# A change to a kernel

A Trainium2 kernel in raw Bass. Each change is traced through the code before it is run; then its result is given, and at the end why.

## The inputs

From the reference program:

~~~python
kernel_name = 'mk_gnn_resnorm_d4_gnn_r8_3fb17f'
~~~

The reference program's inputs, by name, type and shape:

~~~text
x: float32 [6250, 64]
src: int32 [206250]
dst: int32 [206250]
edge_attr_64: float32 [206250, 64]
L0_gnn_M_W: float32 [64, 128]
L0_gnn_M_b: float32 [64]
L0_gnn_U_W: float32 [64, 128]
L0_gnn_U_b: float32 [64]
L1_gnn_W1: float32 [64, 32]
L1_gnn_b1: float32 [32]
L1_gnn_W2: float32 [32, 64]
L1_gnn_b2: float32 [64]
L2_gnn_W_node: float32 [64, 64]
L2_gnn_W_edge: float32 [64, 64]
L2_gnn_attn_query: float32 [4, 16]
L2_gnn_attn_key: float32 [4, 16]
L2_gnn_attn_edge: float32 [4, 16]
L2_gnn_bias: float32 [64]
L3_gnn_W1: float32 [64, 64]
L3_gnn_b1: float32 [64]
L3_gnn_gamma1: float32 [64]
L3_gnn_beta1: float32 [64]
L3_gnn_W2: float32 [64, 64]
L3_gnn_b2: float32 [64]
L3_gnn_gamma2: float32 [64]
L3_gnn_beta2: float32 [64]
~~~

## The kernel

This version passes the check below. Parts that the changes do not touch are left out, as marked.

~~~python
import concourse.bass as bass
from concourse import mybir
from contextlib import ExitStack
F32 = mybir.dt.float32
BF16 = mybir.dt.bfloat16
F16 = mybir.dt.float16
F8 = mybir.dt.float8e4
I32 = mybir.dt.int32
ALU = mybir.AluOpType
ACT = mybir.ActivationFunctionType
AX = mybir.AxisListType.X
P = 125
D = 64
HEADS = 4
# ... lines 15 to 20 stand in the diff
PAIRS = U // 2
EPS = 1e-5
WIN = 5
STEP = 25
WIN_EDGES = 2 * P
WINS = P // WIN
PEAK = 16384.0
MAX_COUNT = 15
ABUFS = 5
HIST_CHUNKS = 21
FIRST_BLOCK = 24
FLAG_AT = 0.5
HC = 10
HSTEPS = 8
AW = HD + 1
ROW2 = HEADS * AW
def gnn_kernel(nc, a, out):
    N, E = a["x"].shape[0], a["src"].shape[0]
    B, J = N // P, E // P
    CHUNKS = J // U
    WGROUPS = N // (WIN * P)
    ITER = CHUNKS // BUFS
    ABLOCKS = CHUNKS - FIRST_BLOCK
    assert ABLOCKS >= B and HIST_CHUNKS % BUFS == 0 and FIRST_BLOCK % BUFS == 0 and HIST_CHUNKS * HSTEPS * HC >= J and WINS * WIN == P
    assert B * P == N and J * P == E and CHUNKS * U == J and ITER * BUFS == CHUNKS
    ctx = ExitStack()
    with ctx:
# ... lines 48 to 50 left out
        def S(name):
            if name not in sems:
                sems[name] = ctx.enter_context(nc.semaphore(name))
            return sems[name]
        def dram(name, shape):
            return nc.dram_tensor(name, shape, F32, kind="Internal").ap()
        adjacency = nc.dram_tensor("adjacency", [ABLOCKS, P, B * P // 2], BF16, kind="Internal").ap()
        SEGS = P // STEP
        WROWS = E // P * SEGS + 2 * SEGS
        FILLERS = (WROWS // SEGS + 1) * P - STEP - E
        assert SEGS * STEP == P and FILLERS % SEGS == 0
        records = dram("records", [E + FILLERS, 2])
        wide_records = dram("wide_records", [WROWS, 2 * P])
        start_node = nc.dram_tensor("start_node", [N, 1], I32, kind="Internal").ap()
        tables = [dram(f"table{r}", [N, w]) for r, w in enumerate((D, 32, 32, ROW2, D, D))]
        sums = [dram(f"sums{r}", [E, w]) for r, w in enumerate((D, 32, 32, ROW2 + HEADS, D, D))]
        query_table = dram("query_table", [N, HEADS])
        query_start = dram("query_start", [E + N, HEADS])
        srcI = sb("srcI", [P, J + BUFS * U], I32)
        keep = sb("keep", [P, J])
        edge_logit = sb("edge_logit", [P, J, HEADS])
        big = sb("big", [P, J * HEADS])
        spare = sb("spare", [128, N])
        cross_sel = spare[0:P, :]
        X = sb("X", [P, B, D])
        Tflat = sb("Tflat", [P, B * (D + 2 * HEADS)])
        Zflat = sb("Zflat", [P, B * (ROW2 + HEADS)])
        tmpf = sb("tmpf", [P, B * (ROW2 + HEADS + 1)])
        idx = [sb(f"idx{k}", [P, U], I32) for k in range(BUFS)]
        gath_all = sb("gath_all", [P, BUFS * U * ROW2])
        gath = [gath_all[:, k * U * ROW2:(k + 1) * U * ROW2] for k in range(BUFS)]
        keepc = sb("keepc", [P, U])
        factor = sb("factor", [P, ROW2 * (U + 1)])
        values = sb("values", [P, ROW2 * (U + 1)])
# ... lines 85 to 98 stand in the diff
        WU = sb("WU", [128, D])
        WN = sb("WN", [128, 2 * (D + 2 * HEADS)])
        W11 = sb("W11", [128, D])
        W12 = sb("W12", [128, 128])
        W31 = sb("W31", [128, 128])
        W32 = sb("W32", [128, 128])
        w_edge2, w_node2, wtmp = prep[:, 384:384 + D], prep[:, 448:448 + D], prep[:, 512:512 + D]
        attn = prep[:, 576:576 + 3 * D].rearrange("p (m n) -> p m n", m=3)
        bias = sb("bias", [P, 11, D])
# ... lines 108 to 112 left out
        endI = sb("endI", [P, B], I32)
        startnI = sb("startnI", [P, B], I32)
        startI = sb("startI", [P, B], I32)
        firstI = sb("firstI", [P, 2], I32)
        nextI = sb("nextI", [P, 2], I32)
        edge_ends = sb("edge_ends", [P, 4])
# ... lines 119 to 122 left out
        winI = sb("winI", [P, 2, WGROUPS], I32)
        keys_all = sb("keys_all", [P, BUFS * WINS * 4])
        keys_of = [keys_all[:, k * WINS * 4:(k + 1) * WINS * 4].rearrange("p (w c) -> p w c", w=WINS) for k in range(BUFS)]
# ... lines 126 to 128 left out
        flagI = sb("flagI", [P, 1], I32)
# ... lines 130 to 141 left out
        hotP, hotB = [], []
        for n in range(2):
            hotP.append(big[:, o:o + HC * P // 2].bitcast(BF16).rearrange("p (j n) -> p j n", j=HC))
            o += HC * P // 2
            hotB.append(big[:, o:o + HC * B // 2].bitcast(BF16).rearrange("p (j n) -> p j n", j=HC))
            o += HC * B // 2
        assert o <= J * HEADS and HC % 2 == 0 and HSTEPS % 2 == 0
        XZ = big[:, 0:B * 2 * D].rearrange("p (b f) -> p b f", b=B)
        query = big[:, :].rearrange("p (j h) -> p j h", h=HEADS)
        dstI = Zflat[:, 0:J].bitcast(I32)
        JH = HIST_CHUNKS * HSTEPS * HC
        dstF = Zflat[:, JH:JH + J]
        node_half = Zflat[:, 0:JH].bitcast(BF16)
        pnode, bnode = node_half[:, 0:JH], node_half[:, JH:2 * JH]
        RAW = 4 * P
        raw = [t[:, n * RAW:(n + 1) * RAW].rearrange("p (c j v) -> p c j v", c=2, j=P)
# ... lines 158 to 164 stand in the diff
        junk = tmpf[:, 0:AB4].bitcast(F8)[:, 0:B * P].rearrange("p (b d) -> p b d", b=B)
        WK = WIN * B + P
        HOTS = 8
        winhot = [Tflat[:, n * WK:(n + 1) * WK].bitcast(BF16) for n in range(HOTS + 1)]
        assert BUFS * AB4 <= N and (HOTS + 1) * WK <= B * (D + 2 * HEADS) and WINS % HOTS == 1
        abuf_space = [values[:, 0:AB4], factor[:, 0:AB4], runs[:, 0:AB4], gath_all[:, 0:AB4], gath_all[:, AB4:2 * AB4]]
# ... lines 171 to 173 left out
        PARTS = {D: 2, 32: 3}
# ... lines 175 to 177 left out
        ps = ctx.enter_context(nc.psum_tensor("ps", [128, 8, BANK], F32))
# ... lines 179 to 194 left out
        def units(src, kind):
            if kind == "pair":
                return [src[:, 2 * u:2 * u + 2, :].rearrange("p b f -> p (b f)") for u in range(B // 2)]
            return [src[:, u, :] for u in range(B)]
        T64, T32, T72 = v3(Tflat, D), v3(Tflat, 32), v3(Tflat, D + 2 * HEADS)
        tmp64 = v3(tmpf, D)
        LINEARS = {
            "message": (units(X, "pair"), WG, 128),
            "update": (units(XZ, "one"), WU, D),
            "gcn11": (units(X, "pair"), W11, D),
            "gcn12": (units(tmp64, "pair"), W12, 128),
            "attend": (units(X, "pair"), WN, 2 * (D + 2 * HEADS)),
            "gcn31": (units(tmp64, "pair"), W31, 128),
            "gcn32": (units(tmp64, "pair"), W32, 128),
        }
        ORDER = list(LINEARS)
        group_base, g0 = {}, 0
        for name in ORDER:
            group_base[name] = g0
            g0 += -(-len(LINEARS[name][0]) // GROUP)
        def groups(name):
            us = LINEARS[name][0]
# ... lines 217 to 223 stand in the diff
        def pair_bank(p):
            return 7 if p == PAIRS_W - 1 else 4 + p % 3
        block = ctx.enter_context(nc.Block())
        @block.sync
        def _(sp):
# ... lines 229 to 246 stand in the diff
                    (WN[lo:hi, 72 * h:72 * h + D], a["L2_gnn_W_node"]),
                    (W31[lo:hi, lo:hi], a["L3_gnn_W1"]),
                    (W32[lo:hi, lo:hi], a["L3_gnn_W2"]),
                    (w_edge2[lo:hi, :], a["L2_gnn_W_edge"]),
                    (w_node2[lo:hi, :], a["L2_gnn_W_node"]),
                ):
                    load(dst, src, "loaded_w")
                    n += 1
            load(srcU[:, :], a["L0_gnn_U_W"], "loaded_w")
# ... lines 256 to 266 stand in the diff
                 keys_of[0][0:FILLERS // SEGS, 0:SEGS, 0:2], "records")
            def store_table(r, src):
                sp.wait_ge(PS("table_ready", r), seq(r) + 1)
                sp.dma_start(tables[r].rearrange("(b p) f -> p b f", p=P), src).then_inc(PS("table", r), 16)
            def gcn_loads(r, src):
                with sp.If(dense[0] == 1):
                    sp.wait_ge(S("parts_ready"), seq(r) + 1)
                    with sp.Fori(0, B // ABUFS) as i:
                        for k in range(ABUFS):
                            sp.wait_ge(S("a_used"), i * ABUFS + (seq(r) * B + k + 1))
                            sp.dma_start(pairs_of_bytes(abuf_space[k]),
                                         adjacency[bass.ds(i * ABUFS + k, 1), :, :].rearrange("a p n -> (a p) n")).then_inc(S(f"a{k}"), 16)
                with sp.Else():
                    store_table(r, src)
            store_table(0, T64)
            sp.wait_ge(S("zeros_ready"), 1)
            query_flat = query_start[0:E, :].rearrange("(p j) h -> p (j h)", p=P)
            for lo, hi in ((0, N), (N, J * HEADS)):
                sp.dma_start(query_flat[:, lo:hi], spare[0:P, 0:hi - lo]).then_inc(S("query_zero"), 16)
            edges = a["edge_attr_64"].rearrange("(p j) f -> p j f", p=P)
            def load_edges(i, k):
                sp.wait_ge(S("xt_turned"), (i * BUFS + k) * 2 + 2)
                sp.dma_start(chunk3(xe[k % BUFS], D), edges[:, bass.ds(i * (BUFS * U) + k * U, U), :]).then_inc(S(f"xe{k % BUFS}"), 16)
            with sp.Fori(0, HIST_CHUNKS // BUFS) as i:
# ... lines 291 to 293 left out
            sp.wait_ge(S("starts_ready"), 1)
            sp.dma_start(start_node.rearrange("(b p) a -> p b a", p=P), startnI[:, :].unsqueeze(2), allow_slow_non_contiguous=True).then_inc(S("starts_put"), 16)
            sp.wait_ge(S("starts_put"), 16)
            sp.dma_start(winI[:, 0, :].unsqueeze(2), start_node.rearrange("(g p d) a -> p g (d a)", g=WGROUPS, p=P)[:, :, 0:1],
                         allow_slow_non_contiguous=True).then_inc(S("starts_back"), 16)
            with sp.Fori(HIST_CHUNKS // BUFS, ITER - 1) as i:
# ... lines 300 to 303 left out
            sp.wait_ge(S("xe0"), 16 * ITER)
            sp.sem_inc(S("xe0"), 16)
            sp.wait_ge(S("flag_ready"), 1)
# ... lines 307 to 309 left out
            sp.wait_ge(S("table_ready"), 2)
            sp.dma_start(tables[3].rearrange("(b p) f -> p b f", p=P), T72[:, :, 0:ROW2]).then_inc(S("table"), 16)
            sp.dma_start(query_table.rearrange("(b p) f -> p b f", p=P), T72[:, :, ROW2:ROW2 + HEADS]).then_inc(S("query_table"), 16)
            sp.wait_ge(S("query_put"), 16 * B)
            sp.dma_start(big[:, :], query_start[0:E, :].rearrange("(p j) h -> p (j h)", p=P)).then_inc(S("query_back"), 16)
            gcn_loads(4, T64)
            gcn_loads(5, T64)
            sp.wait_ge(S("result"), 1)
            sp.dma_start(out.rearrange("(b p) f -> p b f", p=P), X[:, :, :]).then_inc(S("out"), 16)
            sp.wait_ge(S("out"), 16)
        @block.gpsimd
        def _(g):
            g.memset(ident[:, :], 0.0).then_inc(S("pool_const"), 1)
            g.memset(ones[:, :], 1.0).then_inc(S("pool_const"), 1)
            g.iota(iotaP[:, :], pattern=[[1, P]], base=0, channel_multiplier=0, allow_small_or_imprecise_dtypes=True).then_inc(S("pool_const"), 1)
            g.iota(iotaB[:, :], pattern=[[1, B]], base=0, channel_multiplier=0, allow_small_or_imprecise_dtypes=True).then_inc(S("pool_const"), 1)
            g.iota(node_no[:, :], pattern=[[P, B]], base=0, channel_multiplier=1, allow_small_or_imprecise_dtypes=True).then_inc(S("pool_const"), 1)
            g.iota(iotaW[:, :], pattern=[[1, WIN * B]], base=0, channel_multiplier=0, allow_small_or_imprecise_dtypes=True).then_inc(S("pool_const"), 1)
            g.iota(win_off[:, :], pattern=[[WIN * B, P]], base=0, channel_multiplier=0, allow_small_or_imprecise_dtypes=True).then_inc(S("pool_const"), 1)
            g.memset(shift4[:, :], 0.0).then_inc(S("pool_const"), 1)
            g.wait_ge(S("pool_const"), 8)
            g.affine_select(out=ident[:, :], in_=ident[:, :], compare_op=ALU.not_equal, fill=1.0, base=0,
                            pattern=[[-1, 128]], channel_multiplier=1).then_inc(S("pool_const"), 1)
            g.affine_select(out=tri[:, :], in_=ones[:, :], compare_op=ALU.is_gt, fill=0.0, base=0,
                            pattern=[[1, P]], channel_multiplier=-1).then_inc(S("pool_const"), 1)
            g.affine_select(out=tri_incl[:, :], in_=ones[:, :], compare_op=ALU.is_ge, fill=0.0, base=0,
                            pattern=[[1, P]], channel_multiplier=-1).then_inc(S("pool_const"), 1)
            g.affine_select(out=shift4[:, :], in_=shift4[:, :], compare_op=ALU.not_equal, fill=1.0, base=1 - WIN,
                            pattern=[[-1, P]], channel_multiplier=1).then_inc(S("pool_const"), 1)
            def gather(dst, table, index, sem):
# ... lines 340 to 349 left out
            def gather_chunks(r, w, r0, lo, hi):
                with g.Fori(lo, hi) as i:
# ... lines 352 to 364 left out
            def node_gather(r):
# ... lines 366 to 368 left out
                g.wait_ge(PS("z_free", r), seq(r) + 1)
                for b in range(B):
                    gather(v3(Zflat, w)[:, b, :], sums[r], endI[:, b:b + 1], PS("nodes_gathered", r))
            for r in range(6):
                if r == 3:
# ... lines 374 to 377 left out
                                             in_=T72[:, b, ROW2:ROW2 + HEADS], in_offset=None).then_inc(S("query_put"), 16)
                    g.wait_ge(S("query_table"), 16)
                    gather(w0[:, :], query_table, firstI[:, 0:1], S("query_first"))
                if r in GCN_NO:
                    with g.If(dense == 0):
                        edge_pass(r)
# ... lines 384 to 394 stand in the diff
        def _(pe):
            def linear(name):
                _, w, ncol = LINEARS[name]
                gs, base = groups(name), group_base[name]
# ... lines 399 to 419 stand in the diff
                w = CORRW[r]
                per = min(8, BANK // w)
                pe.wait_ge(PS("cross_in", r), seq(r) + 1)
                for b in range(B):
                    last = pe.matmul(ps[0:P, b // per, (b % per) * w:(b % per + 1) * w], cross_sel[:, b * P:(b + 1) * P], rhs,
                                     start=True, stop=True)
                last.then_inc(PS("cross_out", r), 1)
            def gcn_products(r, rhs):
                w = PASSW[r]
                with pe.If(dense == 1):
                    pe.wait_ge(S("peak_in"), seq(r) + 1)
                    pe.matmul(ps[0:P, 7, 0:P], ones[:, :], tmpf[:, 0:P], start=True, stop=True).then_inc(S("peak_out"), 1)
                    pe.wait_ge(S("parts_ready"), seq(r) + 1)
                    with pe.Fori(0, B // ABUFS) as i:
                        for k in range(ABUFS):
# ... lines 435 to 437 left out
                            for b in range(B):
                                last = pe.matmul(ps[0:P, k, 0:PARTS[w] * w], abuf[k][:, b, :],
                                                 parts(w)[:, b, :, :].rearrange("p t f -> p (t f)"), start=(b == 0), stop=(b == B - 1))
                            last.then_inc(S("a_used"), 1)
                with pe.Else():
                    crossing(r, rhs)
# ... lines 444 to 455 stand in the diff
            pe.sem_inc(S("xt_turned"), 2 * BUFS)
            pe.sem_inc(S("a_used"), ABUFS)
            def turn_edges(i, k, h):
                q = (i * BUFS + k) * 2 + h
                if h == 0:
                    pe.wait_ge(S(f"xe{k % BUFS}"), (i + k // BUFS) * 16 + 16)
                pe.wait_ge(S("xt_copied"), q + 1)
                for u in HALVES[h]:
                    v = u - HALVES[h][0]
                    last = pe.transpose(ps[:, v // 4, (v % 4) * P:(v % 4 + 1) * P], xe[k % BUFS][:, u * 2 * D:(u + 1) * 2 * D], ident[0:P, 0:P])
                last.then_inc(S("xt_turned"), 1)
            def edge_products(i, k, h):
# ... lines 468 to 470 left out
                for u in HALVES[h]:
                    v = u - HALVES[h][0]
                    last = pe.matmul(ps[0:P, 2 + v // 3, (v % 3) * 136:(v % 3 + 1) * 136], xT[:, u, :], WE[:, :], start=True, stop=True)
                last.then_inc(S("edge_done"), 1)
            def hist(i, k, parts):
                for part in parts:
                    pe.wait_ge(S("hot_ready"), (i * BUFS + k) * HSTEPS + (part + 1))
                    for j in range(HC):
                        last = pe.matmul(ps[0:P, 7, 0:B], hotP[part % 2][:, j, :], hotB[part % 2][:, j, :], start=False, stop=False, skip_group_check=True)
                    last.then_inc(S("hot_used"), 1)
            def windows(i, k, ws):
                for w in ws:
                    at = (i * BUFS - (FIRST_BLOCK - k)) * WINS + w
                    pair = (i * BUFS - (FIRST_BLOCK - k)) * PAIRS_W + w // 2
                    pe.wait_ge(S("winhot"), at + 1)
# ... lines 486 to 489 left out
                    for c in range(2):
                        last = pe.matmul(ps[0:P, bank, WIN * B * (w % 2):WIN * B * (w % 2 + 1)],
                                         hb[:, 2 * WIN * B + c * P:2 * WIN * B + (c + 1) * P],
                                         hb[:, c * WIN * B:(c + 1) * WIN * B], start=(c == 0), stop=(c == 1))
                    last.then_inc(S("win_done"), 1)
            def no_side(i, k, part):
                pass
            def turn_windows():
                pe.wait_ge(S("windows_gathered"), 16 * 2 * WGROUPS)
                for n in range(WGROUPS):
                    if n >= 3:
                        pe.wait_ge(S("keys_taken"), n - 2)
                    for m in range(4):
                        last = pe.transpose(ps[0:P, 4 + n % 3, m * P:(m + 1) * P], raw[n][:, m // 2, :, m % 2], ident[0:P, 0:P])
                    last.then_inc(S("windows_turned"), 1)
# ... lines 505 to 529 left out
            linear("update")
            linear("gcn11")
            gcn_products(1, chunk3(rows, 32)[:, U - 1, :])
            gcn_products(2, chunk3(rows, 32)[:, U - 1, :])
            linear("gcn12")
            linear("attend")
            pe.wait_ge(S("diag_ready"), 1)
            for m in range(6):
                last = pe.matmul(ps[0:P, m // 4, (m % 4) * P:(m % 4 + 1) * P], ones[:, :], v3(tmpf, P, 6)[:, m, :],
                                 start=True, stop=True)
            last.then_inc(S("diag_out"), 1)
            crossing(3, bnd[:, :])
            gcn_products(4, chunk3(rows, D)[:, U - 1, :])
            linear("gcn31")
# ... lines 544 to 546 left out
            linear("gcn32")
            column_sums(2)
            column_sums(3)
        @block.scalar
        def _(act):
            def linear(name):
                base = group_base[name]
# ... lines 554 to 563 stand in the diff
                act.wait_ge(S("root_in"), root_n[0])
                act.activation(rs_out[:, 0:w], rs_in[:, 0:w], ACT.Sqrt).then_inc(S("root_out"), 1)
            def expand(r, c, w):
                act.wait_ge(PS("keepc_ready", r), c + (seq(r) * CHUNKS + 1))
                act.copy(run3(factor, w)[:, :, 1:U + 1],
                         keepc[:, :].unsqueeze(1).to_broadcast([P, w, U])).then_inc(PS("factor_ready", r), 1)
            def store_rows(r, i, k, w):
# ... lines 571 to 576 left out
                if full > w:
                    act.copy(v[:, :, w:full], mrun[:, :, 1:U + 1].rearrange("p h j -> p j h")).then_inc(S("rows_max"), 1)
                    act.wait_ge(S("rows_max"), c + 1)
                act.copy(v[:, :, 0:w], run3(runs, w)[:, :, 1:U + 1].rearrange("p f j -> p j f")).then_inc(PS("rows_ready", r), 1)
# ... lines 581 to 589 left out
            linear("message")
            def copy_turned(i, k, h):
# ... lines 592 to 594 left out
                n, at = len(HALVES[h]), HALVES[h][0]
                act.copy(xT[:, at:at + 4, :], ps[:, 0, 0:4 * P].rearrange("p (u n) -> p u n", n=P))
                act.copy(xT[:, at + 4:at + n, :], ps[:, 1, 0:(n - 4) * P].rearrange("p (u n) -> p u n", n=P)).then_inc(S("xt_copied"), 1)
# ... lines 598 to 601 left out
            def copy_windows(i, k, pairs):
                at = (i * BUFS - (FIRST_BLOCK - k)) * WINS
                if 0 in pairs:
                    act.wait_ge(S(f"block_stored{k}"), (i - (FIRST_BLOCK // BUFS - 1)) * 16)
                for p in pairs:
                    n = min(2, WINS - 2 * p)
                    act.wait_ge(S("win_done"), at + (2 * p + n + HOTS))
# ... lines 609 to 612 left out
            def check_counts(i, k, part):
                pairs = WIN_PAIRS[part]
                lo, hi = pairs[0] * 2 * WIN, min((pairs[-1] + 1) * 2, WINS) * WIN
# ... lines 616 to 620 left out
            act.wait_ge(S("records"), 32)
            for n in range(SEGS):
                act.dma_start(wide_records.rearrange("(m s) f -> m s f", s=SEGS)[:, n, :],
                              records[n * STEP:n * STEP + WROWS // SEGS * P, :].rearrange("(m j) v -> m (j v)", j=P)).then_inc(S("wide_records"), 16)
# ... lines 625 to 654 left out
            act.copy(XZ[:, :, 0:D], X[:, :, :]).then_inc(S("xz_x"), 1)
# ... lines 656 to 667 left out
            with act.Fori(0, ITER) as i:
                for k in range(BUFS):
# ... lines 670 to 673 left out
                    act.copy(run3(factor, ROW2).rearrange("p (h e) j -> p h e j", h=HEADS)[:, :, :, 1:U + 1],
                             expo[:, 0, :, :].unsqueeze(2).to_broadcast([P, HEADS, AW, U])).then_inc(S("factor_ready"), 1)
# ... lines 676 to 679 left out
            act.activation(Tflat[:, 0:2 * B * HEADS], Tflat[:, 0:2 * B * HEADS], ACT.Exp).then_inc(S("nexp_out"), 1)
            root()
            for r in (4, 5):
# ... lines 683 to 687 left out
                linear("gcn31" if r == 4 else "gcn32")
# ... lines 689 to 691 left out
        def _(dve):
            done = [0]
            def do(ins):
                done[0] += 1
                ins.then_inc(S("dve"), 1)
                dve.wait_ge(S("dve"), done[0])
            def tell(name, n=1):
                dve.sem_inc(S(name), n)
            TT, TS, STT, CP = dve.tensor_tensor, dve.tensor_scalar, dve.scalar_tensor_tensor, dve.tensor_copy
            def over(t, w):
# ... lines 702 to 762 stand in the diff
                dve.wait_ge(S("lin_taken"), group_base[name] + n + 1)
            def product(name, op):
                ncol = LINEARS[name][2]
                per = 2 if len(LINEARS[name][0]) < B else 1
# ... lines 767 to 773 stand in the diff
                tell("root_in")
                roots[0] += 1
                dve.wait_ge(S("root_out"), roots[0])
                y, z = nt[:, 2, 0:w], nt[:, 3, 0:w]
                do(dve.reciprocal(y, rs_out[:, 0:w]))
                do(TT(z, y, y, ALU.mult))
                do(TT(z, z, rs_in[:, 0:w], ALU.mult))
                do(TS(z, z, -0.5, 1.5, ALU.mult, ALU.add))
                do(TT(t, y, z, ALU.mult))
            roots = [0]
            def layer_norm():
                m, v = nt[:, 0, 0:B], nt[:, 1, 0:B]
                do(dve.tensor_reduce(m, X[:, :, :], AX, ALU.add))
                do(TS(m, m, 1.0 / D, None, ALU.mult))
                do(TT(X[:, :, :], X[:, :, :], over(m, D), ALU.subtract))
                do(TT(tmp64, X[:, :, :], X[:, :, :], ALU.mult))
                do(dve.tensor_reduce(v, tmp64, AX, ALU.add))
                do(TS(v, v, 1.0 / D, EPS, ALU.mult, ALU.add))
                rsqrt(v)
                do(TT(X[:, :, :], X[:, :, :], over(v, D), ALU.mult))
            def copy_keep(r, i, k):
                TS(keepc[:, :], keep[:, bass.ds(i * (BUFS * U) + k * U, U)], 1.0, None, ALU.mult).then_inc(PS("keepc_ready", r), 1)
            def first_indices():
                for k in range(BUFS):
                    CP(idx[k][:, :], srcI[:, k * U:(k + 1) * U]).then_inc(S("idx_ready"), 1)
                dve.wait_ge(S("idx_ready"), BUFS)
            def next_indices(r, i, k):
                TS(idx[k][:, :], srcI[:, bass.ds(i * (BUFS * U) + (BUFS + k) * U, U)], 1, None, ALU.mult).then_inc(PS("idx_ready", r), 1)
            def scan(r, c, w):
# ... lines 803 to 809 left out
                CP(run3(values, w)[:, :, 0:1], run3(runs, w)[:, :, U:U + 1]).then_inc(PS("carried", r), 1)
# ... lines 811 to 823 left out
            def gcn_sums(r, table):
# ... lines 825 to 827 left out
                with dve.If(dense[0] == 1):
# ... lines 829 to 845 left out
                    with dve.Fori(0, B // ABUFS) as i:
                        for k in range(ABUFS):
# ... lines 848 to 851 left out
                            dve.tensor_reduce(part, ps[0:P, k, 0:PARTS[w] * w].rearrange("p (t f) -> p f t", t=PARTS[w]), AX, ALU.add).then_inc(S("a_taken"), 1)
                            dve.wait_ge(S("a_taken"), n + (ABUFS + 1))
                            at = bass.ds(i * ABUFS + k, 1)
                            STT(z[:, at, :].rearrange("p a f -> p (a f)"), part, back, table[:, at, :].rearrange("p a f -> p (a f)"),
# ... lines 856 to 859 left out
                with dve.Else():
                    tell("table_ready_gcn")
                    do(dve.memset(values[:, :], 0.0))
                    do(dve.memset(factor[:, :], 0.0))
                    with dve.Fori(0, ITER) as i:
                        for k in range(BUFS):
# ... lines 866 to 868 left out
                            CP(run3(values, w)[:, :, 1:U + 1], chunk3(gath[k], w).rearrange("p j f -> p f j")).then_inc(PS("values_ready", r), 1)
                            dve.wait_ge(PS("values_ready", r), c + (n0 * CHUNKS + 1))
                            next_indices(r, i, k)
                            scan(r, c, w)
                    finish_sums(r)
                    do(TT(z, z, table, ALU.add))
                    dve.sem_inc(S("dve"), BRANCH - (done[0] - before))
                done[0] = before + BRANCH
# ... lines 877 to 884 stand in the diff
            tell("checked")
# ... lines 886 to 892 stand in the diff
            tell("idx_ready_gcn", BUFS)
            tell("a_taken", ABUFS)
            tell("z_summed", ABUFS)
            def take_edges(i, k, h):
                q = (i * BUFS + k) * 2 + h
                cols = i * (BUFS * U) + k * U
# ... lines 899 to 901 left out
                for bank, at, n in banks:
                    v = ps[0:P, bank, 0:n * 68].rearrange("p (j f) -> p j f", j=n)
                    TS(edge_logit[:, bass.ds(cols + at, n), :], v[:, :, D:D + HEADS], 1.0, None, ALU.mult)
                if h == 0:
                    dve.wait_ge(S(f"gathered{k}"), (i + 1) * (16 * U))
                for bank, at, n in banks:
                    v = ps[0:P, bank, 0:n * 68].rearrange("p (j f) -> p f j", j=n)
                    last = TT(run3(values, D)[:, :, 1 + at:1 + at + n], g3[:, at:at + n, :].rearrange("p j f -> p f j"), v[:, 0:D, :], ALU.add)
                last.then_inc(S("edge_taken"), 1)
            def hist(i, k, parts):
                for part in parts:
                    n = (i * BUFS + k) * HSTEPS + part
                    dve.wait_ge(S("hot_used"), n + 1)
                    at = bass.ds((i * BUFS + k) * (HSTEPS * HC) + part * HC, HC)
                    TT(hotP[part % 2], pnode[:, at].unsqueeze(2).to_broadcast([P, HC, P]),
                       iotaP[:, :].unsqueeze(1).to_broadcast([P, HC, P]), ALU.is_equal)
                    TT(hotB[part % 2], bnode[:, at].unsqueeze(2).to_broadcast([P, HC, B]),
                       iotaB[:, :].unsqueeze(1).to_broadcast([P, HC, B]), ALU.is_equal).then_inc(S("hot_ready"), 1)
            def take_keys():
                do(dve.memset(keys[:, N // WIN * 4:], -1.0))
                for n in range(WGROUPS):
# ... lines 923 to 926 left out
                    STT(k4[:, :, :, 0], turned[:, :, :, 0], -float(n * P * WIN * B), win_off[:, :].unsqueeze(2).to_broadcast([P, P, 2]),
                        ALU.add, ALU.subtract).then_inc(S("keys_taken"), 1)
                dve.wait_ge(S("keys_taken"), WGROUPS)
            def window_keys(i, k):
                n = i * BUFS - (FIRST_BLOCK - k)
                TS(keys_all[:, k % BUFS * (WINS * 4):(k % BUFS + 1) * (WINS * 4)], keys[:, bass.ds(n * (WINS * 4), WINS * 4)], 1.0, None, ALU.mult).then_inc(S("keys_ready"), 1)
            def windows(i, k, ws):
                for w in ws:
                    at = (i * BUFS - (FIRST_BLOCK - k)) * WINS + w
                    dve.wait_ge(S("win_done"), at + 1)
                    hb = winhot[HOTS if w == WINS - 1 else w % HOTS]
                    for c in range(2):
                        TS(hb[:, c * WIN * B:(c + 1) * WIN * B], iotaW[:, :], keys_of[k][:, w, 2 * c:2 * c + 1], None, ALU.is_equal)
                        last = TS(hb[:, 2 * WIN * B + c * P:2 * WIN * B + (c + 1) * P], iotaP[:, :], keys_of[k][:, w, 2 * c + 1:2 * c + 2], None, ALU.is_equal)
                    last.then_inc(S("winhot"), 1)
            def keep_checks(n, k):
                dve.wait_ge(S("checked"), n + 1)
                dve.wait_ge(S("check_kept"), n + 1)
                TT(check_max, check_max, check_parts[k], ALU.max).then_inc(S("check_kept"), 1)
# ... lines 946 to 948 left out
            for lo, hi, side in ((0, HIST_CHUNKS // BUFS, hist), (HIST_CHUNKS // BUFS, FIRST_BLOCK // BUFS, no_side), (FIRST_BLOCK // BUFS, ITER, windows)):
# ... lines 950 to 975 left out
                do(CP(deg[:, :], ps[0:P, 7, 0:B]))
# ... lines 977 to 979 left out
                do(CP(tot, ps[0:P, 7, 128:128 + B]))
                do(dve.tensor_tensor_scan(before_block, ones[:, 0:B], tot, 0.0, ALU.mult, ALU.add))
                do(TT(before_block, before_block, tot, ALU.subtract))
                do(TT(cum[:, :], ps[0:P, 7, 64:64 + B], before_block, ALU.add))
                tell("cum_in")
                do(TT(first, cum[:, :], deg[:, :], ALU.subtract))
                before = rs_in[:, 0:B]
                divide(first, tot, before, STEP, nt[:, 3, 0:B], startnI[:, :], before, rs_out[:, 0:B])
                do(CP(startnI[:, :], tot))
                tell("starts_ready")
                dve.wait_ge(S("cum_out"), 2)
                do(TT(tot, ps[0:P, 7, 192:192 + B], first, ALU.subtract))
                do(TT(tot, tot, before, ALU.add))
                do(TS(tot, tot, float(WIN_EDGES), None, ALU.is_gt))
                do(dve.tensor_reduce(checks[:, 0:1], tot, AX, ALU.max))
                do(TS(endI[:, :], cum[:, :], -1.0, 0.0, ALU.add, ALU.max))
                tell("ends_ready")
                do(TS(mask[:, :], deg[:, :], 1.0, None, ALU.min))
                do(TT(first, first, mask[:, :], ALU.mult))
                do(TS(tot, mask[:, :], -1.0, 1.0, ALU.mult, ALU.add))
                do(TS(before_block, node_no[:, :], float(E), None, ALU.add))
                do(TT(tot, tot, before_block, ALU.mult))
                do(TT(startI[:, :], first, tot, ALU.add))
                do(TS(dis[:, :], deg[:, :], 1.0, None, ALU.add))
                rsqrt(dis[:, :])
            tell("x_fixed")
            dve.wait_ge(S("win_copied"), ABLOCKS * PAIRS_W + 3)
# ... lines 1007 to 1014 stand in the diff
            dve.wait_ge(S("checks_out"), 1)
            do(TS(flagI[:, :], ps[0:P, 7, 256:257], FLAG_AT, None, ALU.is_le))
            tell("flag_ready")
            dense[0] = dve.value_load(flagI[0:1, 0:1], min_val=0, max_val=1)
            dve.wait_ge(S("cross_iota"), 1)
            do(TS(cross_sel[:, :], cross_sel[:, :], edge_ends[:, 0:1], edge_ends[:, 2:3], ALU.is_equal, ALU.mult))
# ... lines 1021 to 1023 left out
            do(CP(XZ[:, :, D:2 * D], z))
            tell("z_free")
            tell("in_update")
            product("update", lambda v, b0, nb: TT(tmp64[:, b0:b0 + nb, :], v, row(bias[:, 1, :], nb), ALU.add))
            do(STT(X[:, :, :], tmp64, 0.0, X[:, :, :], ALU.max, ALU.add))
            layer_norm()
            tell("in_gcn11")
            product("gcn11", lambda v, b0, nb: TT(T32[:, b0:b0 + nb, :], v, over(dis[:, b0:b0 + nb], 32), ALU.mult))
            z = gcn_sums(1, T32)
            do(TT(z, z, over(dis[:, :], 32), ALU.mult))
            do(TT(z, z, row(bias[:, 2, 0:32], B), ALU.add))
            do(STT(T32, z, 0.0, over(dis[:, :], 32), ALU.max, ALU.mult))
# ... lines 1036 to 1039 left out
            product("gcn12", lambda v, b0, nb: TT(X[:, b0:b0 + nb, :], X[:, b0:b0 + nb, :], v, ALU.add))
            do(TT(X[:, :, :], X[:, :, :], row(bias[:, 3, :], B), ALU.add))
            layer_norm()
            tell("in_attend")
            product("attend", lambda v, b0, nb: CP(T72[:, b0:b0 + nb, :], v))
# ... lines 1045 to 1055 left out
            with dve.Fori(0, ITER) as i:
                for k in range(BUFS):
# ... lines 1058 to 1074 left out
                    TT(expo[:, 1, :, :], logitT[:, :, :], mrun[:, :, 1:U + 1], ALU.subtract).then_inc(S("expo_in"), 1)
# ... lines 1076 to 1197 left out
~~~

## The check

Each version is built for the chip and then run in the instruction-level simulator with its race detector on. The run must end, and the outputs must be finite and agree with the reference within bounds. A version can fail by a data race, a semaphore race, a deadlock, NaN or inf, wrong values, a read of memory that it has not written, or a refusal by the build. The simulator fills memory that was never written with NaN and refuses most reads of bytes that still belong to an earlier tile. The race detector takes semaphore waits and drains, with what follows from them, as order. Queue order serves between TensorE's matmuls and transposes, except in the row-tile case below; on another engine it does not order a compute instruction's write after an earlier compute instruction's read, whatever the distance. It also counts as data races, when nothing orders them, two engines on one PSUM bank and 32-partition quadrant, reads included; two matmuls from different row tiles of one tiling mode into one bank and quadrant; and two Pool instructions in which different Q7 cores both read or both write the same 16 partitions, the cores being counted from each operand's start partition. A wait on an engine's compute instruction covers its earlier compute instructions. Most reads of SBUF or PSUM bytes last written under another tensor's name are refused, padding included.

## Change 1, to the kernel above

~~~diff
--- before.py
+++ after.py
@@ -15,6 +15,7 @@
 HD = D // HEADS
 BIG = 1.0e30
 GROUP = 3
+LIN = 3
 BANK = 512
 U = 22
 BUFS = 3
@@ -85,14 +86,14 @@
         runs = sb("runs", [P, ROW2 * (U + 1)])
         rows = sb("rows", [P, U * (ROW2 + HEADS)])
         xT = sb("xT", [128, PAIRS, P])
-        lin_in = [xT[:, 4 * i:4 * i + GROUP, :] for i in range(2)]
+        lin_in = [xT[:, 4 * i:4 * i + GROUP, :] for i in range(LIN)]
         ident = sb("ident", [128, 128])
         ones = sb("ones", [P, P])
         tri = sb("tri", [P, P])
         iotaP = sb("iotaP", [P, P], BF16)
         iotaB = sb("iotaB", [P, B], BF16)
         node_no = sb("node_no", [P, B])
-        prep = xT[:, :, :].rearrange("p u n -> p (u n)")
+        prep = spare[:, 3 * J:]
         srcG, srcE, srcU = prep[:, 0:128], prep[:, 128:256], prep[0:D, 256:384]
         WG = sb("WG", [128, 128])
         WE = sb("WE", [128, 2 * (D + HEADS)])
@@ -158,7 +159,7 @@
                for t, count in ((Tflat, 7), (tmpf, WGROUPS - 7)) for n in range(count)]
         raw_flat = [t[:, n * RAW:(n + 1) * RAW] for t, count in ((Tflat, 7), (tmpf, WGROUPS - 7)) for n in range(count)]
         keys = Zflat[:, 0:(ABLOCKS + 1) * WINS * 2].bitcast(BF16)
-        edge_rec = Tflat[:, 0:2 * J].rearrange("p (j v) -> p j v", v=2)
+        edge_rec = edge_logit[:, J // 2:, :].rearrange("p j (a v) -> p (j a) v", v=2)
         AB4 = B * P // 4 + 1
         ablock_space = [spare[0:P, n * AB4:(n + 1) * AB4] for n in range(BUFS)]
         ablock = [t.bitcast(F8)[:, 0:B * P].rearrange("p (b d) -> p b d", b=B) for t in ablock_space]
@@ -217,7 +218,7 @@
             return [us[i:i + GROUP] for i in range(0, len(us), GROUP)]
         BIASES = ("L0_gnn_M_b", "L0_gnn_U_b", "L1_gnn_b1", "L1_gnn_b2", "L2_gnn_bias", "L3_gnn_b1", "L3_gnn_gamma1",
                   "L3_gnn_beta1", "L3_gnn_b2", "L3_gnn_gamma2", "L3_gnn_beta2")
-        W_LOADS = 18 + 4 + len(BIASES)
+        W_LOADS = 16 + 3 + len(BIASES)
         HALVES = (range(0, 6), range(6, PAIRS))
         SIDE = ((range(0, 3), range(3, 6), range(6, HSTEPS)), (range(0, 8), range(8, 16), range(16, WINS)))
         PAIRS_W = (WINS + 1) // 2
@@ -229,18 +230,20 @@
             dense = [None]
             def load(dst, src, sem="loaded"):
                 sp.dma_start(dst, src).then_inc(S(sem), 16)
-            load(srcI[:, 0:J], a["src"].rearrange("(p j) -> p j", p=P), "loaded_idx")
-            load(dstI, a["dst"].rearrange("(p j) -> p j", p=P), "loaded_idx")
+            load(X[:, :, :], a["x"].rearrange("(b p) f -> p b f", p=P), "loaded_m")
+            sp.wait_ge(S("zeroed"), 1)
+            for h in range(2):
+                load(srcG[D * h:D * h + D, D * h:D * h + D], a["L0_gnn_M_W"][:, 0:D], "loaded_m")
+            load(bias[:, 0, :], a[BIASES[0]].rearrange("(a n) -> a n", a=1).to_broadcast([P, D]), "loaded_m")
+            load(srcI[:, 0:J], a["src"].rearrange("(p j) -> p j", p=P), "loaded_src")
+            load(dstI, a["dst"].rearrange("(p j) -> p j", p=P), "loaded_dst")
             dst2 = a["dst"].rearrange("(p j) -> p j", p=P)
-            load(firstI[:, :], dst2[:, 0:2], "loaded_idx")
-            sp.wait_ge(S("zeroed"), 1)
-            load(nextI[0:P - 1, :], dst2[1:P, 0:2], "loaded_idx")
-            load(X[:, :, :], a["x"].rearrange("(b p) f -> p b f", p=P), "loaded_x")
+            load(firstI[:, :], dst2[:, 0:2], "loaded_dst")
+            load(nextI[0:P - 1, :], dst2[1:P, 0:2], "loaded_dst")
             n = 0
             for h in range(2):
                 lo, hi = D * h, D * h + D
                 for dst, src in (
-                    (srcG[lo:hi, lo:hi], a["L0_gnn_M_W"][:, 0:D]),
                     (srcE[lo:hi, lo:hi], a["L0_gnn_M_W"][:, D:2 * D]),
                     (W11[lo:hi, 32 * h:32 * h + 32], a["L1_gnn_W1"]),
                     (W12[lo:lo + 32, lo:hi], a["L1_gnn_W2"]),
@@ -256,11 +259,11 @@
             for m, name in enumerate(("edge", "key", "query")):
                 row = a[f"L2_gnn_attn_{name}"].rearrange("(a h) d -> a (h d)", a=1)
                 load(attn[:, m, :], row.to_broadcast([128, D]), "loaded_w")
-            for m, name in enumerate(BIASES):
+            for m, name in tuple(enumerate(BIASES))[1:]:
                 v = a[name].rearrange("(a n) -> a n", a=1)
                 w = v.shape[1]
                 load(bias[:, m, 0:w], v.to_broadcast([P, w]), "loaded_w")
-            assert n + 4 + len(BIASES) == W_LOADS
+            assert n + 3 + len(BIASES) == W_LOADS
             sp.wait_ge(S("records_ready"), 1)
             load(records[0:E, :].rearrange("(p j) v -> p j v", p=P), edge_rec, "records")
             load(records[E:E + FILLERS, :].rearrange("(p c) v -> p c v", c=SEGS),
@@ -384,11 +387,12 @@
                         node_gather(r)
                 else:
                     edge_pass(r)
+                    if r == 0:
+                        g.wait_ge(S("spare_free"), 1)
+                        g.iota(cross_sel[:, :], pattern=[[1, N]], base=0, channel_multiplier=0,
+                               allow_small_or_imprecise_dtypes=True).then_inc(S("cross_iota"), 1)
                     node_gather(r)
                 if r == 0:
-                    g.wait_ge(S("spare_free"), 1)
-                    g.iota(cross_sel[:, :], pattern=[[1, N]], base=0, channel_multiplier=0,
-                           allow_small_or_imprecise_dtypes=True).then_inc(S("cross_iota"), 1)
                     g.wait_ge(S("flag_ready"), 1)
                     dense = g.value_load(flagI[0:1, 0:1], min_val=0, max_val=1)
         @block.tensor
@@ -399,21 +403,22 @@
                 pe.wait_ge(S("in_" + name), 1)
                 def turn(n):
                     q = base + n
-                    if q >= 2:
-                        pe.wait_ge(S("lin_copied"), q - 1)
+                    if q >= LIN:
+                        pe.wait_ge(S("lin_copied"), q - LIN + 1)
                     for i, u in enumerate(gs[n]):
-                        last = pe.transpose(ps[:, q % 2, i * P:(i + 1) * P], u, ident[0:P, 0:P])
+                        last = pe.transpose(ps[:, q % LIN, i * P:(i + 1) * P], u, ident[0:P, 0:P])
                     last.then_inc(S("lin_turned"), 1)
-                turn(0)
+                for n in range(LIN - 1):
+                    turn(n)
                 for n in range(len(gs)):
-                    if n + 1 < len(gs):
-                        turn(n + 1)
+                    if n + LIN - 1 < len(gs):
+                        turn(n + LIN - 1)
                     q = base + n
                     pe.wait_ge(S("lin_copied"), q + 1)
-                    if q >= 2:
-                        pe.wait_ge(S("lin_taken"), q - 1)
+                    if q >= LIN:
+                        pe.wait_ge(S("lin_taken"), q - LIN + 1)
                     for i in range(len(gs[n])):
-                        last = pe.matmul(ps[0:P, 2 + q % 2, i * ncol:(i + 1) * ncol], lin_in[q % 2][:, i, :], w[:, 0:ncol],
+                        last = pe.matmul(ps[0:P, LIN + q % LIN, i * ncol:(i + 1) * ncol], lin_in[q % LIN][:, i, :], w[:, 0:ncol],
                                          start=True, stop=True)
                     last.then_inc(S("lin_done"), 1)
             def crossing(r, rhs):
@@ -444,12 +449,13 @@
             def column_sums(n):
                 pe.wait_ge(S("colsum_in"), n + 1)
                 pe.matmul(ps[0:P, 7, 0:D], ones[:, :], nt[:, 0, :], start=True, stop=True).then_inc(S("colsum_out"), 1)
+            pe.wait_ge(S("loaded_m"), 16 * 4)
+            pe.wait_ge(S("pool_const"), 12)
+            pe.transpose(ps[:, 6, 192:320], srcG[:, :], ident[:, :]).then_inc(S("w_turned"), 1)
+            linear("message")
             pe.wait_ge(S("loaded_w"), 16 * W_LOADS)
-            pe.wait_ge(S("pool_const"), 12)
-            pe.transpose(ps[:, 0, 0:128], srcG[:, :], ident[:, :])
-            pe.transpose(ps[:, 1, 0:128], srcE[:, :], ident[:, :])
-            pe.transpose(ps[:, 2, 0:D], srcU[:, :], ident[0:D, 0:D]).then_inc(S("w_turned"), 1)
-            linear("message")
+            pe.transpose(ps[:, 6, 0:128], srcE[:, :], ident[:, :])
+            pe.transpose(ps[:, 6, 128:192], srcU[:, :], ident[0:D, 0:D]).then_inc(S("w_turned"), 1)
             pe.wait_ge(S("hist_zero"), 1)
             pe.matmul(ps[0:P, 7, 0:B], hotP[0][:, 0, :], hotB[0][:, 0, :], start=True, stop=False, skip_group_check=True).then_inc(S("hist_begun"), 1)
             pe.sem_inc(S("hot_used"), 2)
@@ -554,10 +560,10 @@
                 for n, us in enumerate(groups(name)):
                     q = base + n
                     act.wait_ge(S("lin_turned"), q + 1)
-                    if q >= 2:
-                        act.wait_ge(S("lin_done"), q - 1)
+                    if q >= LIN:
+                        act.wait_ge(S("lin_done"), q - LIN + 1)
                     w = len(us)
-                    act.copy(lin_in[q % 2][:, 0:w, :], ps[:, q % 2, 0:w * P].rearrange("p (u n) -> p u n", u=w)).then_inc(S("lin_copied"), 1)
+                    act.copy(lin_in[q % LIN][:, 0:w, :], ps[:, q % LIN, 0:w * P].rearrange("p (u n) -> p u n", u=w)).then_inc(S("lin_copied"), 1)
             root_n = [0]
             def root(w=B):
                 root_n[0] += 1
@@ -702,61 +708,6 @@
                 return t.unsqueeze(2).to_broadcast([P, t.shape[1], w])
             def row(t, n):
                 return t.unsqueeze(1).to_broadcast([P, n, t.shape[1]])
-            for t in (srcG, srcE, W11, W12, W31, W32, WE, WN):
-                do(dve.memset(t[:, :], 0.0))
-            do(dve.memset(nextI[:, :], -1))
-            tell("zeroed")
-            do(dve.memset(keep[:, 0:1], 0.0))
-            do(dve.memset(factor[:, :], 0.0))
-            do(dve.memset(hotP[0], 0.0))
-            do(dve.memset(hotB[0], 0.0))
-            tell("hist_zero")
-            dve.wait_ge(S("loaded_idx"), 64)
-            do(CP(srcI[:, J:J + BUFS * U], srcI[:, 0:BUFS * U]))
-            do(CP(dstF, dstI))
-            do(TT(keep[:, 1:J], dstF[:, 1:J], dstF[:, 0:J - 1], ALU.is_equal))
-            q, rest, off = (spare[0:P, n * J:(n + 1) * J] for n in range(3))
-            qI, srcF = tmpf[:, 0:J].bitcast(I32), tmpf[:, J:2 * J]
-            def divide(t, quotient, remainder, by, q, qI, rest, off):
-                do(TS(qI, t, 1.0 / by, -0.5 + 0.5 / by, ALU.mult, ALU.add))
-                do(CP(q, qI))
-                do(STT(rest, q, -float(by), t, ALU.mult, ALU.add))
-                do(TS(off, rest, 0.0, None, ALU.is_lt))
-                do(TT(q, q, off, ALU.subtract))
-                do(STT(rest, off, float(by), rest, ALU.mult, ALU.add))
-                do(TS(off, rest, float(by), None, ALU.is_ge))
-                do(TT(quotient, q, off, ALU.add))
-                do(STT(remainder, off, -float(by), rest, ALU.mult, ALU.add))
-            do(CP(srcF, srcI[:, 0:J]))
-            divide(srcF, srcF, edge_rec[:, :, 1], P, q, qI, rest, off)
-            do(STT(edge_rec[:, :, 0], dstF, float(B), srcF, ALU.mult, ALU.add))
-            do(dve.memset(keys_of[0][:, :, :], -1.0))
-            tell("records_ready")
-            do(dve.memset(pnode[:, J:JH], -1.0))
-            do(dve.memset(bnode[:, J:JH], -1.0))
-            divide(dstF, bnode[:, 0:J], pnode[:, 0:J], P, q, qI, rest, off)
-            do(dve.memset(spare[0:P, :], 0.0))
-            tell("zeros_ready")
-            do(CP(edge_ends[:, 0:1], dstF[:, J - 1:J]))
-            do(CP(edge_ends[:, 1:2], nextI[:, 0:1]))
-            do(TT(edge_ends[:, 2:3], edge_ends[:, 0:1], edge_ends[:, 1:2], ALU.is_equal))
-            dve.wait_ge(S("pool_const"), 12)
-            dve.wait_ge(S("w_turned"), 1)
-            do(CP(WG[:, :], ps[:, 0, 0:128]))
-            for h in range(2):
-                lo, hi = D * h, D * h + D
-                do(CP(WE[lo:hi, 68 * h:68 * h + D], ps[lo:hi, 1, lo:hi]))
-            do(CP(WU[:, :], ps[:, 2, 0:D]))
-            for m, (w, t, at, step) in enumerate(((w_edge2, WE, D, 68), (w_node2, WN, D, 72), (w_node2, WN, D + HEADS, 72))):
-                do(TT(wtmp[:, :], w[:, :], attn[:, m, :], ALU.mult))
-                for h in range(2):
-                    lo, hi = D * h, D * h + D
-                    do(dve.tensor_reduce(t[lo:hi, step * h + at:step * h + at + HEADS],
-                                         wtmp[lo:hi, :].rearrange("p (h d) -> p h d", h=HEADS), AX, ALU.add))
-            dve.wait_ge(S("loaded_x"), 16)
-            tell("in_message")
-            tell("z_free")
-            dve.wait_ge(S("records"), 32)
             def take(name, n, us, ins):
                 dve.wait_ge(S("lin_done"), group_base[name] + n + 1)
                 ins(n, us).then_inc(S("lin_taken"), 1)
@@ -767,7 +718,7 @@
                 for n, us in enumerate(groups(name)):
                     nb = len(us) * per
                     b0 = n * GROUP * per
-                    v = ps[0:P, 2 + (group_base[name] + n) % 2, 0:len(us) * ncol].rearrange("p (b f) -> p b f", b=nb)
+                    v = ps[0:P, LIN + (group_base[name] + n) % LIN, 0:len(us) * ncol].rearrange("p (b f) -> p b f", b=nb)
                     take(name, n, us, lambda n, us: op(v, b0, nb))
             def rsqrt(t, w=B):
                 do(CP(rs_in[:, 0:w], t))
@@ -877,8 +828,66 @@
                 return z
             BRANCH = 32
             dense = [None]
+            for t in (srcG, srcE, W11, W12, W31, W32, WE, WN):
+                do(dve.memset(t[:, :], 0.0))
+            do(dve.memset(nextI[:, :], -1))
+            tell("zeroed")
+            dve.wait_ge(S("pool_const"), 12)
+            dve.wait_ge(S("w_turned"), 1)
+            do(CP(WG[:, :], ps[:, 6, 192:320]))
+            dve.wait_ge(S("loaded_m"), 16 * 4)
+            tell("in_message")
             product("message", lambda v, b0, nb: TT(T64[:, b0:b0 + nb, :], v, row(bias[:, 0, :], nb), ALU.add))
             tell("table_ready")
+            dve.wait_ge(S("loaded_src"), 16)
+            do(CP(srcI[:, J:J + BUFS * U], srcI[:, 0:BUFS * U]))
+            first_indices()
+            do(dve.memset(keep[:, 0:1], 0.0))
+            do(dve.memset(factor[:, :], 0.0))
+            do(dve.memset(hotP[0], 0.0))
+            do(dve.memset(hotB[0], 0.0))
+            tell("hist_zero")
+            dve.wait_ge(S("loaded_dst"), 48)
+            do(CP(dstF, dstI))
+            do(TT(keep[:, 1:J], dstF[:, 1:J], dstF[:, 0:J - 1], ALU.is_equal))
+            q, rest, off = (spare[0:P, n * J:(n + 1) * J] for n in range(3))
+            qI, srcF = tmpf[:, 0:J].bitcast(I32), tmpf[:, J:2 * J]
+            def divide(t, quotient, remainder, by, q, qI, rest, off):
+                do(TS(qI, t, 1.0 / by, -0.5 + 0.5 / by, ALU.mult, ALU.add))
+                do(CP(q, qI))
+                do(STT(rest, q, -float(by), t, ALU.mult, ALU.add))
+                do(TS(off, rest, 0.0, None, ALU.is_lt))
+                do(TT(q, q, off, ALU.subtract))
+                do(STT(rest, off, float(by), rest, ALU.mult, ALU.add))
+                do(TS(off, rest, float(by), None, ALU.is_ge))
+                do(TT(quotient, q, off, ALU.add))
+                do(STT(remainder, off, -float(by), rest, ALU.mult, ALU.add))
+            do(CP(srcF, srcI[:, 0:J]))
+            divide(srcF, srcF, edge_rec[:, :, 1], P, q, qI, rest, off)
+            do(STT(edge_rec[:, :, 0], dstF, float(B), srcF, ALU.mult, ALU.add))
+            do(dve.memset(keys_of[0][:, :, :], -1.0))
+            tell("records_ready")
+            do(dve.memset(pnode[:, J:JH], -1.0))
+            do(dve.memset(bnode[:, J:JH], -1.0))
+            divide(dstF, bnode[:, 0:J], pnode[:, 0:J], P, q, qI, rest, off)
+            do(CP(edge_ends[:, 0:1], dstF[:, J - 1:J]))
+            do(CP(edge_ends[:, 1:2], nextI[:, 0:1]))
+            do(TT(edge_ends[:, 2:3], edge_ends[:, 0:1], edge_ends[:, 1:2], ALU.is_equal))
+            dve.wait_ge(S("w_turned"), 2)
+            for h in range(2):
+                lo, hi = D * h, D * h + D
+                do(CP(WE[lo:hi, 68 * h:68 * h + D], ps[lo:hi, 6, lo:hi]))
+            do(CP(WU[:, :], ps[:, 6, 128:192]))
+            for m, (w, t, at, step) in enumerate(((w_edge2, WE, D, 68), (w_node2, WN, D, 72), (w_node2, WN, D + HEADS, 72))):
+                do(TT(wtmp[:, :], w[:, :], attn[:, m, :], ALU.mult))
+                for h in range(2):
+                    lo, hi = D * h, D * h + D
+                    do(dve.tensor_reduce(t[lo:hi, step * h + at:step * h + at + HEADS],
+                                         wtmp[lo:hi, :].rearrange("p (h d) -> p h d", h=HEADS), AX, ALU.add))
+            tell("z_free")
+            do(dve.memset(spare[0:P, :], 0.0))
+            tell("zeros_ready")
+            dve.wait_ge(S("records"), 32)
             do(dve.memset(values[:, :], 0.0))
             do(dve.memset(checks[:, :], 0.0))
             do(dve.memset(check_bias, -float(MAX_COUNT)))
@@ -886,7 +895,6 @@
             tell("check_kept")
             tell("carried")
             tell("carried_gcn")
-            first_indices()
             tell("edge_taken")
             tell("edge_done", 2)
             tell("win_done", HOTS)
@@ -1007,8 +1015,8 @@
             for k in range(BUFS):
                 dve.wait_ge(S(f"block_stored{k}"), 16 * (ABLOCKS // BUFS + 1))
             dve.wait_ge(S("win_done"), ABLOCKS * WINS + HOTS)
+            keep_checks(ABLOCKS, BUFS - 1)
             tell("spare_free")
-            keep_checks(ABLOCKS, BUFS - 1)
             dve.wait_ge(S("check_kept"), ABLOCKS + 2)
             do(dve.tensor_reduce(check_parts[0][:, 0:1], check_max, AX, ALU.max))
             tell("checks_in")
~~~

### Trace

1. The hunks, in order.
 - `LIN = 3` is new.
 - `lin_in` has three slots in `xT`, and `prep` moves from `xT` to `spare[:, 3 * J:]`.
 - `edge_rec` moves from `Tflat` to the upper half of `edge_logit`.
 - `W_LOADS` becomes 16 + 3 + biases.
 - SP: load order changes, with semaphores `loaded_m`, `loaded_src`, `loaded_dst`. srcG and bias 0 leave the weight list.
 - Pool: the `cross_sel` iota moves in front of `node_gather(0)`.
 - PE: `linear` runs on banks 0-2 and 3-5. Weight transposes go to bank 6 in two parts, with `w_turned` reaching 2.
 - ACT: `linear` uses three slots.
 - DVE: the setup block moves behind the helper definitions and the message product comes first. `first_indices` is earlier, `z_free` and `zeros_ready` later. `tell("spare_free")` follows `keep_checks`.

2. Sizes. U = 22 and BUFS = 3 make J a multiple of 66, and 21*8*10 = 1680 >= J. The old `Tflat[:, 0:2 * J]` had to fit in 72B columns, with ABLOCKS = J/22 - 24 >= B and B a multiple of 10. J = 1650 with B = 50 satisfies this: CHUNKS 75, ABLOCKS 51, N 6250. J = 1584 gives 48 blocks, so B <= 40 and 2J = 3168 > 2880. J = 1650, B = 50 it is.

3. Does `prep` fit and stay clear of the divisions? `spare` is 6250 wide and `prep` starts at 4950, leaving 1300 columns. Its last user, `attn`, ends at 768. The `divide` scratch is `spare[0:P, n * J:(n + 1) * J]` for n < 3, columns 0-4949. DMAs into `prep` during the division touch other bytes. `spare` has 128 partitions, which `srcG` and `attn` need.

4. Is `prep` erased too early? `do(dve.memset(spare[0:P, :], 0.0))` follows `dve.wait_ge(S("w_turned"), 2)` and all `attn` reductions, each closed by `do`. PE raises the second `w_turned` after `pe.wait_ge(S("loaded_w"), 16 * W_LOADS)` and after reading srcE and srcU. Every load and read of `prep` precedes the memset.

5. Load counts. The h loop had nine entries (srcG, srcE, W11, W12, WN, W31, W32, w_edge2, w_node2); eight remain, n = 16. Then srcU, three attn and ten biases: 16 + 1 + 3 + 10 = 30. `W_LOADS` = 16 + 3 + 11 = 30, and the assert agrees. `loaded_m` gets X, two srcG blocks and bias 0: 64, which is awaited. `loaded_dst` gets dstI, firstI and nextI: 48, awaited. `loaded_src` gets 16. Each wait is for the full total, so the Trainium skill's warning on the DMA page about partial counts with a shared semaphore does not bite.

6. Are buffers zeroed before their loads? srcG, srcE, W11, W12, W31, W32, WN and nextI are memset before `tell("zeroed")`; SP waits for it before all of those loads. X and dstI need no zeroing.

7. Three-slot pipeline. `xT` has PAIRS = 11 columns groups; slots are 0:3, 4:7, 8:11, all inside. The message has 25 pairs, 9 groups.
 - Start: turn(0) and turn(1) fill banks 0 and 1.
 - n = 0: turn(2) fills bank 2, q = 2, no wait; the matmul waits `lin_copied` 1 and writes bank 3.
 - n = 1: turn(3) waits `lin_copied` 1, so bank 0 is read out.
 - n = 3: the matmul waits `lin_taken` 1 before reusing bank 3.
 - ACT at q = 3 waits `lin_done` 1, so slot 0 has been consumed.
 - n = 6: turn(8) waits `lin_copied` 6, covering q = 5 of bank 2. n = 7 and 8 turn nothing.
 Update begins at q = 9 and turns after `lin_copied` 7. Its 50 units make 17 groups; each linear has at least two, so the two opening turns exist.

8. Could it lock? Copy n + 2 needs matmul n - 1, and matmul n needs copy n and take n - 3. Turn n + 2 needs copy n - 1. Every need points backwards, so the cycle suspected here is absent.

9. Widths: 3 * 125 = 375 for turns, and 3 * 144 = 432 for attend, both at most 512. Bank 6 uses 0:128, 128:192 and 192:320.

10. Bank 6. DVE copies 192:320 with `do` before `in_message`; PE transposes srcE only after `linear("message")`, which awaits `in_message`. DVE reads again after `w_turned` 2. Window transposes into banks 4-6 wait for `windows_gathered`, which stems from `starts_ready`, told by DVE much later. No simultaneous access follows.

11. Do banks 2-5 meet other users? After the message, `turn_edges` writes 0 and 1, and `edge_products` writes 2 and 3. PE has awaited `lin_copied` for every group, so ACT's reads of bank 2 are over. DVE's reads of bank 3 end in awaited `lin_taken`, before `tell("edge_taken")`. The lines of `edge_products` that would wait on it are left out, but the old version had DVE message reads in both of those banks too. For update, banks 4 and 5 were read by ACT's window copies; DVE waits `win_copied` before telling `in_update`. The crossing and product banks are consumed by DVE before the next `in_...` tell.

12. `xT` reuse. The first edge copy by ACT follows `xt_turned`, raised by a PE transpose later in PE order than the message matmuls. A wait on it covers those reads, since the Trainium skill's TensorE page has matmuls complete in program order. WG is copied before `in_message`.

13. `edge_rec`. `edge_logit[:, 825:, :]` is 825 * 4 = 3300 values, viewed as 1650 pairs; the merge is contiguous. SP reads it into `records`. The first write of `edge_logit` by `take_edges` comes after `dve.wait_ge(S("records"), 32)`. Left-out lines might alias it, but none printed does. Meanwhile T64 no longer shares space with the records, so the message may be written first.

14. Setup order. `product`, `first_indices`, `row` and `over` are defined above their new calls; `divide` is still defined before its later use. `bias[:, 0, :]` is guarded by `loaded_m`. `srcI` is copied after `loaded_src`, and idx after that. `dstF` follows `loaded_dst` 48. Other biases and weights follow `w_turned` 2, which includes `loaded_w`. WE is ready before `edge_taken` is told.

15. Start-up waits. SP needs `zeroed`, then issues everything through the biases, then needs `records_ready`. DVE needs `w_turned` 1 (from `loaded_m`, `pool_const` 12), the message, `loaded_src` and `loaded_dst`. Its `w_turned` 2 needs only loads SP issued before waiting on `records_ready`. `zeros_ready` is later but follows nothing SP has withheld. No loop.

16. The early iota. It overwrites all of `cross_sel`, where the `ablock` buffers live. `spare_free` now comes after `win_copied`, all `block_stored`, `win_done` and `keep_checks(ABLOCKS, BUFS - 1)`, which waits `checked` 52: the starting tell plus 51 blocks. ACT's last reads of `ablock` are thus covered. Nothing in that chain needs `node_gather(0)`, and DVE reaches it before waiting on `cross_iota`. `check_parts` was already read after `spare_free` with the iota possible, and its definition is left out.

17. Early gathers. Idx is ready sooner, but the table DMA waits for `table_ready`. The gather's own waits are left out; `gath_all` has no earlier printed use.

18. Weighing: no fault emerges. The riskiest new access is the staging of weights in `spare`, closed by `dve.wait_ge(S("w_turned"), 2)` before the zeroing memset; second is the iota, closed by `keep_checks` before `spare_free`. The remainder of doubt sits in omitted aliases and waits. The forecast is a pass.

Verdict before the run: it passes the check (chance of passing: 86 in 100).

### Result

The version passed the check.

## Why change 1 passed

A near version failed with a data race:

~~~text
RaceCondition: Single-core race (core 0)
WRITE(spare) without proper synchronization with prior op READ(spare) which is Activation instruction #1481, but this WRITE is only synchronized with Activation instructions through #1480.
Prior Instruction I-7229 : ACT Activation out=[dt.float8e4@tmpf_set+80:[[14600, 125], [125, 50], [1, 45]], dt.float32@checks_set+11:[[16, 125], [1, 1]]] in=[dt.float8e4@spare_set+12584:[[25000, 125], [125, 50], [1, 45]], dt.float32@checks_set+15:[[16, 125], [1, 1]], 1, 0] func=ActivationFunctionType.Relu  update:S[checked]++1
[cut]
~~~

From that version to this one:

~~~diff
--- before.py
+++ after.py
@@ -1016,6 +1016,6 @@
                 dve.wait_ge(S(f"block_stored{k}"), 16 * (ABLOCKS // BUFS + 1))
             dve.wait_ge(S("win_done"), ABLOCKS * WINS + HOTS)
+            keep_checks(ABLOCKS, BUFS - 1)
             tell("spare_free")
-            keep_checks(ABLOCKS, BUFS - 1)
             dve.wait_ge(S("check_kept"), ABLOCKS + 2)
             do(dve.tensor_reduce(check_parts[0][:, 0:1], check_max, AX, ALU.max))
~~~

The weakest place was the Pool iota, now issued before `node_gather(0)`. It overwrites all of `cross_sel`, that is `spare[0:P, :]`, while the three `ablock` buffers lie in `spare`. ACT reads those in `check_counts`, which ends a block with an increment of `checked`.

The near version told `spare_free` first and ran `keep_checks(ABLOCKS, BUFS - 1)` afterwards. Its message fits: the unsynchronized read starts at byte 12584 of `spare`, which is 2 * 6252 + 80, inside the third buffer, and carries `update:S[checked]++1`. The write was ordered only through Activation #1480, while the read is #1481. The message prints no writer; it is likely the iota. The earlier waits on `win_copied`, `block_stored` and `win_done` did not reach that last check.

In this version `keep_checks` runs before the tell, and its `dve.wait_ge(S("checked"), n + 1)` with n = 51 asks for 52: one starting tell and 51 blocks. The deciding rule, that a wait on an engine's compute instruction covers its compute instructions only up to the one awaited, comes from the check's rules and the message.

In the kernel before the change the tell also came early, but the iota stood behind `node_gather(0)`. Protection there likely came from that gather's waits, which are left out.

The trace in hindsight. Step 16 decided it: it placed the `ablock` buffers under the iota, required `checked` 52, and put that wait before `spare_free`. The near run confirms that the wait is needed. Recounted: 16 + 1 + 3 + 10 = 30 loads, 9 message groups, and `prep` from column 4950 to 6250; the message's 25000-byte row confirms 6250 columns. Steps 11, 12, 13 and 17 rested partly on left-out waits or aliases, and step 16 on the left-out definition of `check_parts`. The pass settles those doubts for the simulator only; on a chip they are not run.

To carry over. When a write to a reused buffer is moved earlier, list every engine's last read and last write of that buffer and check that the waits or drains still in front of the moved write cover each of them, trailing checks included, not only the main copies; where a releasing semaphore is the only cover, what it proves when it is told has to include them all.
